# A change to a kernel

A Trainium2 kernel in raw Bass. Each change is traced through the code before it is run; then its result is given, and at the end why.

## The inputs

The reference program's inputs, by name, type and shape:

~~~text
L0_attn_x: float32 [2, 1024, 128]
L0_attn_Wq: float32 [128, 128]
L0_attn_Wk: float32 [128, 128]
L0_attn_Wv: float32 [128, 128]
L0_attn_Wbeta: float32 [128, 32]
L0_attn_bbeta: float32 [32]
L0_attn_Wo: float32 [128, 128]
L0_attn_bo: float32 [128]
L0_attn_ln_gamma: float32 [128]
L0_attn_ln_beta: float32 [128]
L0_ffn_router_w: float32 [8, 128]
L0_ffn_w1: float32 [8, 128, 512]
L0_ffn_w2: float32 [8, 512, 128]
L0_c: float32 [2, 128]
L0_wmod: float32 [128, 768]
~~~

## The kernel

This version passes the check below. Parts that the changes do not touch are left out, as marked.

~~~python
import numpy as np
import concourse.bass as bass
from concourse import mybir
from contextlib import ExitStack
F32 = mybir.dt.float32
BF16 = mybir.dt.bfloat16
U32 = mybir.dt.uint32
ALU = mybir.AluOpType
ACT = mybir.ActivationFunctionType
AX = mybir.AxisListType
P = 128
B, S, DM = 2, 1024, 128
H, DH, C = 16, 8, 2
HC = H * C
ROPE_HALF = DH // 2
NE, FF = 8, 512
TOPK = 2
NTOK = B * S
PAIRS = NTOK * TOPK
CAP = int(1.25 * PAIRS / NE) + 1
LN_EPS = 1e-5
DEN_EPS = 1e-6
LOGIT_MAX = float(np.log(0.999 / 0.001))
TG = 4
GPB = S // (TG * P)
GROUPS = B * GPB
BLK = 32
BPT = P // BLK
SUB = 8
NSUB = BLK // SUB
HG = 4
NHG = H // HG
E1 = DH + 1
HALF = H // 2
SW = HALF * E1
HP = BLK // (C * DH)
PW = HP * E1
NB = TG * BPT
GT = TG * P
RW = DM + 2
CM = CAP - 1
CT = CM // P
ARENA = 21248
ROWS = 12 * 512
FA = (CT + 1) // 2
CH = 1 + FA * P
NHALF = [(0, CH), (CH, CAP - CH)]
FT = FF // P
UPS = [(f, n) for n in range(2) for f in range(FT)]
UPS_A = FT + 1
def last_at(e):
    return CT - 2 if e < NE - 1 else FA - 1
# ... lines 53 to 60 left out
NCONST = _at
WALL = 3 * DM + HC
ROWV = 3 * DM + HC
def constants():
# ... lines 65 to 89 left out
    tab = lambda f: np.tile(f(ang).astype(np.float32).reshape(S // P, P, ROPE_HALF).transpose(1, 0, 2).reshape(P, -1), (1, B))
# ... lines 91 to 94 left out
    g, at = np.divmod(np.arange(GROUPS * TG * TOPK), TG * TOPK)
# ... lines 96 to 99 left out
OUT_ORDER = list(range(GROUPS))
POOL_OUT = OUT_ORDER[1::4]
VECTOR_OUT = [g for g in OUT_ORDER if g not in POOL_OUT]
class Event:
    def __init__(self, sem, per, ahead):
        self.sem, self.per, self.ahead = sem, per, per if ahead else 0
    def now(self, step, k=None):
        return step * self.per + (self.ahead + (self.per if k is None else k))
    def before(self, step, k=None):
        assert self.ahead
        return step * self.per + (self.per if k is None else k)
class Part:
    def __init__(self, g, step, lo, hi, banks):
        self.g, self.step, self.lo, self.hi = g, step, lo, hi
        self.n = hi - lo
        self.tiles = range(lo, hi)
        self.T_y, self.T_o, self.T_n, self.T_l, self.T_h = banks
        self.stats = 2 * (2 * lo + 1) if lo else 0
def program(nc, x_d, wall_d, wo_d, rows_d, rwt_d, w1_d, w2_d, ct_d, wmod_d, const_d, bo_d, out_d):
    x_v = x_d.rearrange("b (g t p) c -> (b g) p t c", t=TG, p=P)
    out_v = out_d.rearrange("b (g t p) c -> (b g) p t c", t=TG, p=P)
    disp_d = nc.dram_tensor("dispatched", [ROWS, RW], F32, kind="Internal").ap()
    pair_d = nc.dram_tensor("pair_out", [PAIRS + NTOK, DM], F32, kind="Internal").ap()
    pair_v = pair_d[0:PAIRS, :].rearrange("(g p n) c -> g p (n c)", g=GROUPS, p=P)
    token_v = pair_d[PAIRS:PAIRS + NTOK, :].rearrange("(g p n) c -> g p (n c)", g=GROUPS, p=P)
    def w1_v(e):
        return w1_d[bass.ds(e, 1), :, :].rearrange("e p f -> p (e f)")
    def w2_v(e):
        return w2_d[bass.ds(e, 1), :, :].rearrange("e (f p) h -> p (e f) h", p=P)
    ctx = ExitStack()
    with ctx:
        def sb(name, shape, dt=F32):
            return ctx.enter_context(nc.sbuf_tensor(name, shape, dt))
        def sem(name):
            return ctx.enter_context(nc.semaphore(name))
# ... lines 135 to 141 left out
        K = {n: const[:, s] for n, s in COL.items()}
# ... lines 143 to 181 left out
        X = sb("X", [P, GROUPS, TG * DM])
# ... lines 183 to 272 left out
        last_id = sb("last_id", [NE, 1])
        last_b = sb("last_b", [NE, 1])
        last_idx = sb("last_idx", [NE, 2], U32)
        ps = ctx.enter_context(nc.psum_tensor("ps", [P, 8, 512], F32))
        S_ps = ps[:, 0:NHG, 0:P]
        D_ps = ps[:, 0:NHG, P:2 * P]
        T4 = ps[:, 4, :]
        T5 = ps[:, 5, :]
        T6 = ps[:, 6, :]
        T7 = ps[:, 7, :]
        O_ps = ps[:, 6, 0:H * E1]
        Z_ps = ps[:, 4, 0:TG * HC]
        T7_top = ps[:, 7, 256:512]
# ... lines 286 to 349 left out
        w_done = event("weights_done", TG, "dve")
# ... lines 351 to 366 left out
        row_done = event("h2_rows", 2, "act")
        s_gated_h, s_resid = sem("gated_h2"), sem("input_with_gated_h2")
        lg_ps = event("logits_ps", 1)
        lg_done = event("logits_done", 1)
# ... lines 371 to 375 left out
        slot_steps = event("slot_steps", 6, "dve")
# ... lines 377 to 401 left out
        s_ys, s_yo = sem("pairs_combined"), sem("out_ready")
        s_pys, s_pyo = sem("pool_pairs_combined"), sem("pool_out_ready")
        s_out = sem("out_written")
        def made(n, a):
            return 2 * (n - 1) + a + 1
        def whole(g):
            return Part(g, g, 0, TG, (T6, T7, T4, T7_top, T4))
        half_a = Part(GROUPS - 1, GROUPS - 1, 0, TG - 1, (T4, T5, T4, T4, T5))
        half_b = Part(GROUPS - 1, GROUPS, TG - 1, TG, (T6, T7, T6, T6, T7))
        def rope_table(name, g, lo, hi):
            v = K[name].rearrange("p (g t d) -> p g t d", g=GROUPS, t=TG)[:, g, lo:hi, :]
            return v.unsqueeze(2).to_broadcast([P, hi - lo, 2 * H, ROPE_HALF])
        def proj_bank(g, t):
            return ps[:, 5 - t % 2 if g else 4 + t % 2, :]
        def row_bank(u, a):
            return ps[:, 6 + (u * CT + a) % 2, :]
        def rows_made(e, a):
            return a + 1 + (a > last_at(e))
# ... lines 420 to 424 left out
        def apart(eng):
            eng.sem_inc(s_apart, 1)
# ... lines 427 to 516 left out
            def rows_of(v, g):
                return v[:, bass.ds(g, 1), :].rearrange("p g (t c) -> p (g t) c", c=DM)
# ... lines 519 to 588 left out
        def _(act):
# ... lines 590 to 592 left out
            def input_inv_std(n, lo, hi):
                act.wait_ge(stats_a.sem, stats_a.now(hi - 2))
                a_.activation(log_ve[:, lo:hi], ve[:, lo:hi], ACT.Ln).then_inc(s_log, 1)
                act.wait_ge(s_log, n)
                a_.activation(rstd[:, lo:hi], log_ve[:, lo:hi], ACT.Exp, scale=-0.5).then_inc(s_rstd, 1)
            def inv_std(p, n):
                at = slice(p.lo, p.hi)
                act.wait_ge(stats_b.sem, stats_b.now(p.g, p.stats + (n + 1) * (2 * p.n + 1)))
                a_.activation(log_ve[:, 0, at], ve[:, 0, at], ACT.Ln).then_inc(log_done.sem, 1)
                act.wait_ge(log_done.sem, log_done.now(p.step, n + 1))
                a_.activation(rstd[:, 0, at], log_ve[:, 0, at], ACT.Exp, scale=-0.5).then_inc(rstd_done.sem, 1)
# ... lines 604 to 606 left out
            def rows_of(v, g):
                return v[:, bass.ds(g, 1), :].rearrange("p g (t c) -> p (g t) c", c=DM)
            def normalised(g):
                act.wait_ge(s_shift, min(g + 1, 3))
                at = bass.ds(g + 1, 1)
                for t in range(TG):
                    a_.activation(n1[:, t, :], rows_of(X, g)[:, t, :], ACT.Identity, bias=shift[:, at, t],
                                  scale=rstd[:, at, t]).then_inc(n1_done.sem, 1)
            def layer_input(g):
                act.wait_ge(n1T.sem, n1T.now(g))
                act.wait_ge(s_modc_sb, 3)
                if g:
                    act.wait_ge(keep_done.sem, keep_done.now(g - 1))
                a_.activation(hT[:], T5 if g else T4, ACT.Identity, bias=modc[:, 0, bass.ds(g, 1)], scale=modc[:, 1, bass.ds(g, 1)]).then_inc(hT_done.sem, 1)
            def projections(g):
                for t in range(TG):
                    act.wait_ge(proj.sem, proj.now(g, t + 1))
                    a_.copy(raw[:, t, :], proj_bank(g, t)[:, 0:3 * DM]).then_inc(raw_done.sem, 1)
            def softplus(g):
                act.wait_ge(zclamp.sem, zclamp.now(g))
                a_.activation(ze[:], zl[:], ACT.Exp, scale=-1.0).then_inc(zexp.sem, 1)
                act.wait_ge(zexp.sem, zexp.now(g))
                a_.activation(rate[:], ze[:], ACT.Ln, bias=1.0).then_inc(rate_done.sem, 1)
            def query_factors(g):
                act.wait_ge(expo_ps.sem, expo_ps.now(g))
                for i in range(NSUB):
                    f = a_.activation(fq[:, :, i], T4[:, 0:TG * HC], ACT.Exp, bias=K["qbias"][:, i:i + 1], scale=-1.0)
                f.then_inc(fq_done.sem, 1)
            def key_factors(g):
                act.wait_ge(expo_ps.sem, expo_ps.now(g))
                for i in range(NSUB):
                    f = a_.activation(fk[:].rearrange("p t h i -> p (t h) i")[:, :, i], T5[:, i * TG * HC:(i + 1) * TG * HC],
                                      ACT.Exp, bias=K["kbias"][:, i:i + 1])
                f.then_inc(fk_done.sem, 1)
            def block_factors(g):
                act.wait_ge(expo_ps.sem, expo_ps.now(g))
                a_.activation(ex[:, TG * HC:3 * TG * HC], T4[:, TG * HC:3 * TG * HC], ACT.Exp, scale=-1.0).then_inc(ex_done.sem, 1)
                if g >= 2:
                    act.wait_ge(st_done.sem, st_done.now(g - 2))
                a_.activation(dec[:, g % 2], T4[:, 3 * TG * HC:3 * TG * HC + TG * 2 * BPT], ACT.Exp, scale=-1.0).then_inc(dec_done.sem, 1)
            def feature_exp(g):
                act.wait_ge(rot_done.sem, rot_done.now(g))
                a_.activation(rexp[:], rot[:], ACT.Exp, bias=one_neg[:]).then_inc(rexp_done.sem, 1)
            def query_factors_T(g):
                act.wait_ge(tfq.sem, tfq.now(g))
                for j in range(HG):
                    f = a_.mul(fqx[:, :, :, j, :].rearrange("p t b s -> p (t b) s"),
                               T5.rearrange("p (n s) -> p n s", s=BLK), K["hmask"][:, j:j + 1])
                f.then_inc(fqx_done.sem, 1)
            def keys_T(g, bank=T4):
                act.wait_ge(tk.sem, tk.now(g))
                a_.copy(kT[:], bank).then_inc(kT_done.sem, 1)
            def values(g):
                act.wait_ge(s_dms, 1)
                act.wait_ge(raw_done.sem, raw_done.now(g))
                if g >= 2:
                    act.wait_ge(att_ps.sem, att_ps.now(g - 2))
                a_.copy(v1[:, g % 2, :, :, 0:DH], raw[:, :, 2 * DM:3 * DM].rearrange("p t (h d) -> p t h d", d=DH)).then_inc(v1_done.sem, 1)
            def block_values(g, lo=0, hi=BPT):
                act.wait_ge(v1_done.sem, v1_done.now(g))
                for j in range(lo, hi):
                    a_.mul(vx[:, g % 2, :, j, :], v1[:, g % 2].rearrange("p t h e -> p t (h e)"), K["blk"][:, j:j + 1]).then_inc(vx_done.sem, 1)
            def queries_T(g):
                for a, bank in enumerate((T4, T5)):
                    act.wait_ge(tqi.sem, tqi.now(g, a + 1))
                    a_.copy(qiT[:, a, :], bank).then_inc(qiT_done.sem, 1)
            def copy_scores(g, t):
                act.wait_ge(scored.sem, scored.now(g, t + 1))
                if t >= 2:
                    act.wait_ge(w_done.sem, w_done.now(g, t - 1))
                else:
                    act.wait_ge(w_done.sem, w_done.before(g, TG - 1 + t))
                a_.copy(s_sb[:, t % 2], S_ps).then_inc(s_copied.sem, 1)
            def output_T(p):
                act.wait_ge(yT_ps.sem, yT_ps.now(p.step))
                a_.copy(yT[:, p.lo * P:p.hi * P], p.T_y[:, p.lo * P:p.hi * P]).then_inc(yT_done.sem, 1)
            def second_input(p):
                act.wait_ge(n2T.sem, n2T.now(p.step))
                at = bass.ds(p.g, 1)
                a_.activation(h2T[:, p.lo * P:p.hi * P], p.T_n[:, p.lo * P:p.hi * P], ACT.Identity, bias=modc[:, 2, at], scale=modc[:, 3, at]).then_inc(h2T_done.sem, 1)
            def pair_rows(p):
                act.wait_ge(h2_ps.sem, h2_ps.now(p.step))
                for k in range(TOPK):
                    a_.copy(row[:, p.g, p.lo:p.hi, k, 0:DM], p.T_h.rearrange("p (t c) -> p t c", c=DM)[:, p.lo:p.hi]).then_inc(row_done.sem, 1)
            def gap(p):
                act.wait_ge(dl_done.sem, dl_done.now(p.step))
                a_.activation(de[:, p.lo:p.hi], dl[:, p.lo:p.hi], ACT.Exp).then_inc(de_done.sem, 1)
# ... lines 694 to 696 left out
                    act.wait_ge(s_bo, 16)
                a_.activation(h_keep[:], hT[:], ACT.Identity, bias=bo_col[:], scale=1.0).then_inc(keep_done.sem, 1)
            def act_body(g, more):
                n = g + 1
                m = g + 2
                if more:
                    projections(n)
                    values(n)
                    block_values(n, 0, 2)
                    feature_exp(n)
                    query_factors(n)
                    block_factors(n)
                copy_scores(g, 2)
                if more:
                    key_factors(n)
                copy_scores(g, 3)
                if more:
                    query_factors_T(n)
                    keys_T(n)
                    block_values(n, 2, BPT)
                    if m < GROUPS:
                        normalised(m)
                    output_T(whole(g))
                    queries_T(n)
                    act.wait_ge(o_ps.sem, o_ps.now(g))
                    kept_input(n)
                    inv_std(whole(g), 0)
                    copy_scores(n, 0)
                    if m < GROUPS:
                        layer_input(m)
                    copy_scores(n, 1)
                    inv_std(whole(g), 1)
                    if m < GROUPS:
                        softplus(m)
                    second_input(whole(g))
                    pair_rows(whole(g))
                    gap(whole(g))
                else:
                    output_T(half_a)
                    inv_std(half_a, 0)
                    inv_std(half_a, 1)
                    second_input(half_a)
                    output_T(half_b)
                    pair_rows(half_a)
                    gap(half_a)
                    inv_std(half_b, 0)
                    inv_std(half_b, 1)
                    second_input(half_b)
                    pair_rows(half_b)
                    gap(half_b)
            normalised(0)
            act.wait_ge(s_ms, 4)
            layer_input(0)
            softplus(0)
            projections(0)
            act.wait_ge(s_const, 16)
            values(0)
            block_values(0, 0, 1)
            feature_exp(0)
            query_factors(0)
            key_factors(0)
# ... lines 758 to 765 left out
            normalised(1)
            act.wait_ge(s_bo, 16)
            kept_input(0)
            layer_input(1)
            input_inv_std(3, 3, GROUPS + 1)
            softplus(1)
            for g in range(GROUPS - 1):
                act_body(g, True)
            act_body(GROUPS - 1, False)
            act.preload_act_table(ACT.Silu)
            for i in range(NE // 2):
                for u in range(2):
                    for k, (f, n) in enumerate(UPS):
                        c0, cn = NHALF[n]
                        act.wait_ge(up_ps[u].sem, up_ps[u].now(i, k + 1))
                        if k == 0:
                            act.wait_ge(r_ps[u].sem, r_ps[u].before(i))
                            act.wait_ge(last_done[u].sem, last_done[u].before(i))
                        a_.activation(hid[:, u, f, c0:c0 + cn], ps[:, k % 4, 0:cn], ACT.Silu).then_inc(hid_done[u].sem, 1)
        @block.vector
        def _(dve):
# ... lines 787 to 809 left out
            def rows_of(v, g):
                return v[:, bass.ds(g, 1), :].rearrange("p g (t c) -> p (g t) c", c=DM)
# ... lines 812 to 821 left out
            def rope_products(g, lo=0, hi=TG):
                dve.wait_ge(raw_done.sem, raw_done.now(g, hi))
                uv = raw[:, lo:hi, 0:2 * DM].rearrange("p t (h r d) -> p t h r d", r=2, d=ROPE_HALF)
                for n, (m_, r, name) in enumerate(((m1, 0, "cos"), (m2, 1, "sin"), (m3, 0, "sin"), (m4, 1, "cos"))):
                    v_.tensor_tensor(m_[:, lo:hi], uv[:, :, :, r, :], rope_table(name, g, lo, hi), ALU.mult).then_inc(rope_a.sem, hi - lo)
                    if n == 3 and hi == TG:
                        block_rates(g)
# ... lines 829 to 832 left out
            def rotated(g):
                dve.wait_ge(rope_a.sem, rope_a.now(g))
                flat = lambda m: m[:].rearrange("p t h d -> p (t h) d")
                rv = rot[:].rearrange("p t h (r d) -> p (t h) r d", d=ROPE_HALF)
                v_.scalar_tensor_tensor(rv[:, :, 0, :], flat(m1), 1.0, flat(m2), ALU.add, ALU.subtract).then_inc(rot_done.sem, 1)
                v_.scalar_tensor_tensor(rv[:, :, 1, :], flat(m3), 1.0, flat(m4), ALU.add, ALU.add).then_inc(rot_done.sem, 1)
            def features(g):
                dve.wait_ge(rexp_done.sem, rexp_done.now(g))
                v_.scalar_tensor_tensor(phi[:].rearrange("p t h d -> p (t h d)"), rexp[:].rearrange("p t h d -> p (t h d)"), 1.0,
                                        rot[:].rearrange("p t h d -> p (t h d)"), ALU.min, ALU.max).then_inc(phi_done.sem, 1)
            def decayed_queries(g):
                dve.wait_ge(phi_done.sem, phi_done.now(g))
                dve.wait_ge(ex_done.sem, ex_done.now(g))
                for t in range(TG):
                    f = ex[:, (TG + t) * HC:(TG + t + 1) * HC].rearrange("p (h c) -> p h c", c=C)
                    v_.tensor_tensor(qi[:, t], phi[:, t, 0:H, :].unsqueeze(2).to_broadcast([P, H, C, DH]),
                                     f.unsqueeze(3).to_broadcast([P, H, C, DH]), ALU.mult).then_inc(qi_done.sem, 1)
            def queries_T(g):
                dve.wait_ge(tq.sem, tq.now(g))
                for j in range(HG):
                    f = v_.tensor_scalar(qx[:, :, :, j, :].rearrange("p t b s -> p (t b) s"),
                                         T4.rearrange("p (n s) -> p n s", s=BLK), K["hmask"][:, j:j + 1], None, ALU.mult)
                f.then_inc(qx_done.sem, 1)
            def factors_T(g, bank=T5):
                dve.wait_ge(tfk.sem, tfk.now(g))
                v_.tensor_copy(fkT[:], bank).then_inc(fkT_done.sem, 1)
            def states(g, t, first=False):
                dve.wait_ge(u_ps.sem, u_ps.now(g, t + 1))
                for j in range(BPT):
                    n = BPT * t + j
                    for a in range(2):
                        if n:
                            dve.wait_ge(st_done.sem, st_done.now(g, made(n, a)))
                        elif first:
                            dve.wait_ge(s_state0, 1)
                            dve.wait_ge(dec_done.sem, dec_done.now(g))
                        else:
                            dve.wait_ge(carry_done.sem, carry_done.now(g - 1))
                            dve.wait_ge(dec_done.sem, dec_done.now(g))
                        if n == NB - 1 and a == 0:
                            dve.wait_ge(sbd_done.sem, sbd_done.now(g, 1))
                        at = (2 * t + a) * BPT + j
                        v_.scalar_tensor_tensor(state[:, (n + 1) % NB, a, :], state[:, n, a, :], dec[:, g % 2, at:at + 1],
                                                U_ps[:, a, j, :], ALU.mult, ALU.add).then_inc(st_done.sem, 1)
            def mask_states(g, t):
                dve.wait_ge(st_done.sem, st_done.now(g, made(BPT * t + BPT - 1, 1)))
                if t >= 2:
                    dve.wait_ge(att_ps.sem, att_ps.now(g, t - 1))
                else:
                    dve.wait_ge(att_ps.sem, att_ps.before(g, TG - 1 + t))
                pairs = [P, BPT * 2, SW // PW, PW]
                v_.tensor_tensor(sbd[:, t % 2].rearrange("p j a (h w) -> p (j a) h w", w=PW),
                                 state[:, BPT * t:BPT * (t + 1)].rearrange("p j a w -> p (j a) w").unsqueeze(2).to_broadcast(pairs),
                                 K["smask"].rearrange("p (h w) -> p h w", w=PW).unsqueeze(1).to_broadcast(pairs), ALU.mult).then_inc(sbd_done.sem, 1)
            def gated(g, t):
                dve.wait_ge(s_copied.sem, s_copied.now(g, t + 1))
                if t >= 2:
                    dve.wait_ge(att_ps.sem, att_ps.now(g, t - 1))
                else:
                    dve.wait_ge(att_ps.sem, att_ps.before(g, TG - 1 + t))
                v_.scalar_tensor_tensor(wts[:, t % 2].rearrange("p (a h) t -> p a (h t)", a=NHG), s_sb[:, t % 2], 0.0,
                                        D_ps, ALU.max, ALU.mult).then_inc(w_done.sem, 1)
            def normed(g, t):
                dve.wait_ge(att_ps.sem, att_ps.now(g, t + 1))
                ov_ = O_ps.rearrange("p (h e) -> p h e", e=E1)
                v_.tensor_scalar(den[:, t, :], ov_[:, :, DH], DEN_EPS, None, ALU.add).then_inc(den_done.sem, 1)
                dve.wait_ge(den_done.sem, den_done.now(g, t + 1))
                v_.reciprocal(rden[:, t, :], den[:, t, :]).then_inc(rden_done.sem, 1)
                dve.wait_ge(rden_done.sem, rden_done.now(g, t + 1))
                v_.tensor_tensor(y[:, t], ov_[:, :, 0:DH], rden[:, t, :].unsqueeze(2).to_broadcast([P, H, DH]), ALU.mult).then_inc(y_done.sem, 1)
            def own_norm(p):
                dve.wait_ge(o_ps.sem, o_ps.now(p.step))
                layernorm(p.T_o.rearrange("p (t c) -> p t c", c=DM), 0, stats_b.sem, stats_b.now(p.g, p.stats), p.lo, p.hi)
                ag = attn_g[:].rearrange("p b g c -> p (b g) c")[:, bass.ds(p.g, 1), :].rearrange("p a c -> p (a c)")
                for t in p.tiles:
                    v_.scalar_tensor_tensor(z3[:, t, :], p.T_o[:, t * P:(t + 1) * P], mv[:, 0, t, 0:1], ag, ALU.subtract, ALU.mult).then_inc(z3_done.sem, 1)
                dve.wait_ge(rstd_done.sem, rstd_done.now(p.step, 1))
                dve.wait_ge(xb_done.sem, xb_done.now(p.g))
                for t in p.tiles:
                    dve.wait_ge(z3_done.sem, z3_done.now(p.g, t + 1))
                    x_ = rows_of(X, p.g)[:, t, :]
                    v_.scalar_tensor_tensor(x_, z3[:, t, :], rstd[:, 0, t:t + 1], x_, ALU.mult, ALU.add).then_inc(x2_done.sem, 1)
            def second_statistics(p):
                layernorm(rows_of(X, p.g), 0, stats_b.sem, stats_b.now(p.g, p.stats + 2 * p.n + 1), p.lo, p.hi,
                          ready=lambda t: (x2_done.sem, x2_done.now(p.g, t + 1)))
            def second_norm(p):
                dve.wait_ge(rstd_done.sem, rstd_done.now(p.step, 2))
                for t in p.tiles:
                    v_.tensor_scalar(n2[:, t, :], rows_of(X, p.g)[:, t, :], mv[:, 0, t, 0:1], rstd[:, 0, t:t + 1], ALU.subtract, ALU.mult).then_inc(n2_done.sem, 1)
            def choice(p):
                at = slice(p.lo, p.hi)
                dve.wait_ge(lg_ps.sem, lg_ps.now(p.step))
                v_.tensor_copy(lg[:, at], p.T_l[:, 0:TG * NE].rearrange("p (t e) -> p t e", e=NE)[:, at]).then_inc(lg_done.sem, 1)
                dve.wait_ge(lg_done.sem, lg_done.now(p.step))
                apart(dve)
                for t in p.tiles:
                    v_.max(mx[:, t, :], lg[:, t, :]).then_inc(mx_done.sem, 1)
                for t in p.tiles:
                    dve.wait_ge(mx_done.sem, mx_done.now(p.g, t + 1))
                    apart(dve)
                    v_.max_index(ix[:, t, :], mx[:, t, :], lg[:, t, :]).then_inc(ix_done.sem, 1)
                v_.tensor_tensor(dl[:, at], mx[:, at, 1], mx[:, at, 0], ALU.subtract).then_inc(dl_done.sem, 1)
                dve.wait_ge(ix_done.sem, ix_done.now(p.g, p.hi))
                v_.tensor_copy(ef[:, at], ix[:, at, 0:TOPK]).then_inc(choice_steps.sem, 1)
                dve.wait_ge(choice_steps.sem, choice_steps.now(p.step, 1))
                v_.tensor_tensor(oh[:, at], K["iota"].unsqueeze(1).unsqueeze(1).to_broadcast([P, p.n, TOPK, NE]),
                                 ef[:, at].unsqueeze(3).to_broadcast([P, p.n, TOPK, NE]), ALU.is_equal).then_inc(choice_steps.sem, 1)
                dve.wait_ge(choice_steps.sem, choice_steps.now(p.step, 2))
                v_.tensor_tensor(msk[:, at], oh[:, at, 0, :], oh[:, at, 1, :], ALU.add).then_inc(choice_steps.sem, 1)
            def counted(p):
                dve.wait_ge(choice_steps.sem, choice_steps.now(p.step, 3))
                v_.tensor_reduce(group_count[:], msk[:, p.lo:p.hi].rearrange("p t e -> p e t"), AX.X, ALU.add).then_inc(count_done.sem, 1)
                dve.wait_ge(count_done.sem, count_done.now(p.step, 1))
                v_.tensor_tensor(pre[:, p.step + 1, :], pre[:, p.step, :], group_count[:], ALU.add).then_inc(count_done.sem, 1)
            def slot(p):
                at = slice(p.lo, p.hi)
                dve.wait_ge(rk_ps.sem, rk_ps.now(p.step))
                rkv = p.T_l[:, 64:64 + TG * NE].rearrange("p (t e) -> p t e", e=NE)
                v_.tensor_tensor(rm[:, at], oh[:, at], rkv[:, at].unsqueeze(2).to_broadcast([P, p.n, TOPK, NE]), ALU.mult).then_inc(slot_steps.sem, 1)
                dve.wait_ge(slot_steps.sem, slot_steps.now(p.step, 1))
                v_.tensor_reduce(rk[:, at], rm[:, at], AX.X, ALU.add).then_inc(slot_steps.sem, 1)
                dve.wait_ge(slot_steps.sem, slot_steps.now(p.step, 2))
                v_.tensor_scalar(ov[:, at], rk[:, at], float(CAP), 1e6, ALU.is_ge, ALU.mult).then_inc(slot_steps.sem, 1)
                v_.scalar_tensor_tensor(sl[:, at], ef[:, at], float(CAP), rk[:, at], ALU.mult, ALU.add).then_inc(slot_steps.sem, 1)
                dve.wait_ge(slot_steps.sem, slot_steps.now(p.step, 4))
                v_.tensor_tensor(idx[:, p.g, at], sl[:, at], ov[:, at], ALU.add).then_inc(idx_done.sem, 1)
            def weights(p):
                at = slice(p.lo, p.hi)
                dve.wait_ge(de_done.sem, de_done.now(p.step))
                v_.tensor_scalar(dp[:, at], de[:, at], 1.0, None, ALU.add).then_inc(slot_steps.sem, 1)
                dve.wait_ge(slot_steps.sem, slot_steps.now(p.step, 5))
                w_ = row[:, p.g, at, :, DM + 1]
                v_.reciprocal(w_[:, :, 0], dp[:, at]).then_inc(wrow_done.sem, 1)
                dve.wait_ge(wrow_done.sem, wrow_done.now(p.step, 1))
                v_.tensor_tensor(w_[:, :, 1], w_[:, :, 0], de[:, at], ALU.mult).then_inc(wrow_done.sem, 1)
                v_.scalar_tensor_tensor(shifted[:, at], ef[:, at], float(NE - 1), id_table("to_token", p), ALU.is_equal, ALU.mult).then_inc(slot_steps.sem, 1)
                dve.wait_ge(slot_steps.sem, slot_steps.now(p.step, 6))
                v_.tensor_tensor(row[:, p.g, at, :, DM:DM + 1].bitcast(U32).rearrange("p t k o -> p t (k o)"), shifted[:, at],
                                 id_table("pid", p), ALU.add).then_inc(prow_done.sem, 1)
# ... lines 972 to 999 left out
            def dve_body(g, more):
# ... lines 1001 to 1003 left out
                if more:
                    rope_products(n, 0, TG // 2)
                normed(g, 0)
                if more:
                    rope_products(n, TG // 2, TG)
                    rotated(n)
                states(g, 2)
                if more:
                    features(n)
                gated(g, 2)
                mask_states(g, 2)
                normed(g, 1)
                states(g, 3)
                mask_states(g, 3)
                gated(g, 3)
                if more:
                    queries_T(n)
                    normed(g, 2)
                    decayed_queries(n)
                    factors_T(n)
                    dve.wait_ge(st_done.sem, st_done.now(g))
                    v_.tensor_scalar(state[:, 0], state[:, 0], K["keep"][:, bass.ds(n, 1)], None, ALU.mult).then_inc(carry_done.sem, 1)
                    normed(g, 3)
                    own_norm(whole(g))
                    gated(n, 0)
                    states(n, 0)
                    second_statistics(whole(g))
                    mask_states(n, 0)
                    gated(n, 1)
                    if m < GROUPS:
                        clipped_logits(m)
                    states(n, 1)
                    second_norm(whole(g))
                    mask_states(n, 1)
                    choice(whole(g))
                    slot(whole(g))
                    weights(whole(g))
                    counted(whole(g))
                else:
                    normed(g, 2)
                    own_norm(half_a)
                    normed(g, 3)
                    second_statistics(half_a)
                    second_norm(half_a)
                    choice(half_a)
                    own_norm(half_b)
                    second_statistics(half_b)
                    slot(half_a)
                    second_norm(half_b)
                    counted(half_a)
                    weights(half_a)
                    choice(half_b)
                    slot(half_b)
                    weights(half_b)
            statistics(0)
            dve.wait_ge(s_c, 16)
            v_.tensor_scalar(c_s[:], cT[:], -80.0, None, ALU.max).then_inc(s_cs, 1)
            dve.wait_ge(s_ce, 1)
# ... lines 1062 to 1214 left out
        def _(pe):
# ... lines 1216 to 1227 left out
            def tr(out, in_, **kw):
                return nc.tensor.transpose(out, in_, ident[0:in_.shape[0], 0:in_.shape[0]])
            def keep_streaming(bank, n):
                for _ in range(n):
                    mm(bank.rearrange("p (n c) -> p n c", c=P), ident_b[:], later_b[:].unsqueeze(1).to_broadcast([P, 4, P]), start=True, stop=True)
# ... lines 1233 to 1245 left out
            def project(g, lo, hi):
                for t in range(lo, hi):
                    if t >= 2:
                        pe.wait_ge(raw_done.sem, raw_done.now(g, t - 1))
                    elif t and g < 2:
                        pe.wait_ge(zclamp.sem, zclamp.now(g))
                    elif t and g >= 2:
                        pe.wait_ge(row_done.sem, row_done.now(g - 2))
                    mm(proj_bank(g, t)[:, 0:3 * DM], hT[:, t * P:(t + 1) * P], wall[:, 0:3 * DM], start=True, stop=True).then_inc(proj.sem, 1)
            def exponents(g):
                pe.wait_ge(raw_done.sem, raw_done.now(g))
                pe.wait_ge(rate_done.sem, rate_done.now(g))
                rv = rate[:].rearrange("p t h -> p (t h)")
                mm(T4[:, 448:448 + BPT], rv, K["blk"], start=True, stop=True).then_inc(sum_ps.sem, 1)
                for i in range(NSUB):
                    f = mm(T5[:, i * TG * HC:(i + 1) * TG * HC], K["gk"][:, i * P:(i + 1) * P], rv, start=True, stop=True)
                f.then_inc(expo_ps.sem, 1)
                pe.wait_ge(sums_done.sem, sums_done.now(g))
                for i, n in enumerate(("own", "cq", "ck")):
                    mm(T4[:, i * TG * HC:(i + 1) * TG * HC], K[n], rv, start=True, stop=True)
                mm(T4[:, 3 * TG * HC:3 * TG * HC + TG * 2 * BPT], K["spread"], sums[:].rearrange("p a b -> p (a b)"),
                   start=True, stop=True).then_inc(expo_ps.sem, 1)
# ... lines 1268 to 1290 left out
            def decayed_query_T(g):
                pe.wait_ge(qi_done.sem, qi_done.now(g))
                pe.wait_ge(kT_done.sem, kT_done.now(g))
                pe.wait_ge(fkT_done.sem, fkT_done.now(g))
                for a in range(2):
                    for t in range(TG):
                        f = tr(ps[:, 4 + a, t * P:(t + 1) * P], qi[:, t, a * HALF:(a + 1) * HALF].rearrange("p h c d -> p (h c d)"))
                    f.then_inc(tqi.sem, 1)
            def attention(g, t):
                pe.wait_ge(y_done.sem, y_done.now(g, t) if t else y_done.before(g))
                pe.wait_ge(w_done.sem, w_done.now(g, t + 1))
                apart(pe)
                for h in range(H):
                    for j in range(BPT):
                        r = slice(j * BLK, (j + 1) * BLK)
                        mm(O_ps[r, h * E1:(h + 1) * E1], wts[r, t % 2, h, :], v1[r, g % 2, t, h, :], start=(h == 0), stop=False,
                           skip_group_check=True, tile_position=(j * BLK, j * BLK))
                if t == 0:
                    pe.wait_ge(qiT_done.sem, qiT_done.now(g))
                pe.wait_ge(sbd_done.sem, sbd_done.now(g, t + 1))
                for j in range(BPT):
                    for a in range(2):
                        f = mm(O_ps[j * BLK:(j + 1) * BLK, a * SW:(a + 1) * SW], qiT[:, a, t * P + j * BLK:t * P + (j + 1) * BLK],
                               sbd[:, t % 2, j, a, :], start=False, stop=True, skip_group_check=True, tile_position=(0, j * BLK))
                f.then_inc(att_ps.sem, 1)
            def adds(g, t, first=False):
                if t:
                    pe.wait_ge(st_done.sem, st_done.now(g, 2 * t * BPT))
                    if t == 2 and g:
                        pe.wait_ge(slot_steps.sem, slot_steps.before(g, 1))
                else:
                    if not first:
                        pe.wait_ge(z3_done.sem, z3_done.now(g - 1))
                    pe.wait_ge(vx_done.sem, vx_done.now(g))
                    pe.wait_ge(ks_done.sem, ks_done.now(g))
                for a in range(2):
                    for c in range(HALF // HP):
                        h = a * HALF + c * HP
                        f = mm(U_ps[c * 32:(c + 1) * 32, a, :, :], ks[:, t, h:h + HP].rearrange("p h c d -> p (h c d)"),
                               vx[:, g % 2, t, :, h * E1:h * E1 + PW], start=True, stop=True, tile_position=(0, c * 32))
                f.then_inc(u_ps.sem, 1)
            def scores(g, t):
                pe.wait_ge(w_done.sem, w_done.now(g, t) if t else w_done.before(g))
                apart(pe)
                def head_groups(w, j, st, mv_, **kw):
                    at = w * P
                    for hg in range(NHG):
                        r = slice(hg * 32, hg * 32 + 32)
                        f = mm(ps[j * BLK:(j + 1) * BLK, hg, at:at + P], st(r), mv_(r),
                               skip_group_check=True, tile_position=(hg * 32, j * BLK), **kw)
                    return f
                for hg in range(NHG):
                    mm(ps[:, hg, 0:P], ident_b[:], later_b[:], start=True, stop=False, skip_group_check=True)
                keys = lambda v, j: (lambda r: v[r, t * P + j * BLK:t * P + (j + 1) * BLK])
                queries = lambda v, j: (lambda r: v[r, t, j].rearrange("p h s -> p (h s)"))
                for j in range(BPT):
                    head_groups(0, j, keys(kT, j), queries(qx, j), start=False, stop=True)
                for j in range(BPT):
                    f = head_groups(1, j, keys(fkT, j), queries(fqx, j), start=True, stop=True)
                f.then_inc(scored.sem, 1)
# ... lines 1351 to 1353 left out
            def output_T(p):
                pe.wait_ge(y_done.sem, y_done.now(p.g, p.hi))
                for t in p.tiles:
                    f = tr(p.T_y[:, t * P:(t + 1) * P], y[:, t].rearrange("p h d -> p (h d)"))
                f.then_inc(yT_ps.sem, 1)
            def input_back(p):
                if p.T_o is T7:
                    pe.wait_ge(st_done.sem, st_done.now(p.g))
                pe.wait_ge(keep_done.sem, keep_done.now(p.g))
                for t in p.tiles:
                    mm(p.T_o[:, t * P:(t + 1) * P], h_keep[:, t * P:(t + 1) * P], ident, start=(t == p.lo), stop=False,
                       is_transpose=True, skip_group_check=True)
            def out_project(p):
                pe.wait_ge(yT_done.sem, yT_done.now(p.step))
                for t in p.tiles:
                    f = mm(p.T_o[:, t * P:(t + 1) * P], yT[:, t * P:(t + 1) * P], wo[:], start=False, stop=True,
                           skip_group_check=True)
                f.then_inc(o_ps.sem, 1)
            def second_T(p):
                for t in p.tiles:
                    pe.wait_ge(n2_done.sem, n2_done.now(p.g, t + 1))
                    f = tr(p.T_n[:, t * P:(t + 1) * P], n2[:, t, :])
                f.then_inc(n2T.sem, 1)
            def route(p):
                pe.wait_ge(h2T_done.sem, h2T_done.now(p.step))
                for t in p.tiles:
                    f = mm(p.T_l[:, t * NE:(t + 1) * NE], h2T[:, t * P:(t + 1) * P], rwt[:], start=True, stop=True)
                f.then_inc(lg_ps.sem, 1)
                for t in p.tiles:
                    f = tr(p.T_h[:, t * P:(t + 1) * P], h2T[:, t * P:(t + 1) * P])
                f.then_inc(h2_ps.sem, 1)
            def ranks(p):
                pe.wait_ge(lg_done.sem, lg_done.now(p.step))
                pe.wait_ge(choice_steps.sem, choice_steps.now(p.step, 3))
                if p.step:
                    pe.wait_ge(count_done.sem, count_done.now(p.step - 1))
                at = lambda t: p.T_l[:, 64 + t * NE:64 + p.hi * NE]
                mm(at(p.lo), tri_b[:], msk[:, p.lo:p.hi].rearrange("p t e -> p (t e)"), start=True, stop=False, skip_group_check=True)
                for t in range(p.lo, p.hi - 1):
                    mm(at(t + 1).rearrange("p (t e) -> p t e", e=NE), ones_b[:],
                       msk[:, t:t + 1, :].to_broadcast([P, p.hi - t - 1, NE]), start=False, stop=False, skip_group_check=True)
                mm(at(p.lo).rearrange("p (t e) -> p t e", e=NE), ones_b[:],
                   pre[:, p.step:p.step + 1, :].to_broadcast([P, p.n, NE]), start=False, stop=True, skip_group_check=True).then_inc(rk_ps.sem, 1)
            def pe_body(g, more):
                n, m = g + 1, g + 2
                if more:
                    project(n, 1, TG)
                adds(g, 2)
                scores(g, 2)
                if more:
                    exponents(n)
                attention(g, 1)
                adds(g, 3)
                scores(g, 3)
                if more:
                    query_T(n)
                    attention(g, 2)
                    key_T(n)
                    attention(g, 3)
                    input_back(whole(g))
                    output_T(whole(g))
                    decayed_query_T(n)
                    out_project(whole(g))
                    scores(n, 0)
                    pe.wait_ge(qiT_done.sem, qiT_done.now(n))
                    if m < GROUPS:
                        norm_T(m)
                    keep_streaming(T6, 3)
                    adds(n, 0)
                    keep_streaming(T6, 3)
# ... lines 1424 to 1430 left out
                        pe.wait_ge(zclamp.sem, zclamp.now(m))
                    keep_streaming(T4, 2)
                    second_T(whole(g))
                    if m < GROUPS:
                        project(m, 0, 1)
                    pe.wait_ge(w_done.sem, w_done.now(n, 2))
                    keep_streaming(ps[:, 0, :], 2)
                    route(whole(g))
                    if m == GROUPS:
                        keep_streaming(ps[:, 0, :], 3)
                    ranks(whole(g))
                else:
                    pe.wait_ge(row_done.sem, row_done.before(g))
                    attention(g, 2)
                    input_back(half_a)
                    pe.wait_ge(w_done.sem, w_done.now(g))
                    keep_streaming(ps[:, 0, :], 4)
                    output_T(half_a)
                    attention(g, 3)
                    out_project(half_a)
                    second_T(half_a)
                    input_back(half_b)
                    output_T(half_b)
                    route(half_a)
                    out_project(half_b)
                    ranks(half_a)
# ... lines 1457 to 1570 left out
_OUT = ((B, S, DM), "float32")
def kernel(**inputs):
# ... lines 1573 to 1590 left out
    args = [nc.dram_tensor(n, v.shape, mybir.dt.from_np(v.dtype), kind="ExternalInput").ap() for n, v in arrays.items()]
    out = nc.dram_tensor("out", _OUT[0], F32, kind="ExternalOutput").ap()
# ... lines 1593 to 1596 left out
~~~

## The check

Each version is built for the chip and then run in the instruction-level simulator with its race detector on. The run must end, and the outputs must be finite and agree with the reference within bounds. A version can fail by a data race, a semaphore race, a deadlock, NaN or inf, wrong values, a read of memory that it has not written, or a refusal by the build. The simulator fills memory that was never written with NaN and refuses most reads of bytes that still belong to an earlier tile.

## Change 1, to the kernel above

~~~diff
--- before.py
+++ after.py
@@ -113,7 +113,7 @@
         self.g, self.step, self.lo, self.hi = g, step, lo, hi
         self.n = hi - lo
         self.tiles = range(lo, hi)
-        self.T_y, self.T_o, self.T_n, self.T_l, self.T_h = banks
+        self.T_y, self.T_o, self.T_n, self.T_l, self.T_h, self.T_r = banks
         self.stats = 2 * (2 * lo + 1) if lo else 0
 def program(nc, x_d, wall_d, wo_d, rows_d, rwt_d, w1_d, w2_d, ct_d, wmod_d, const_d, bo_d, out_d):
     x_v = x_d.rearrange("b (g t p) c -> (b g) p t c", t=TG, p=P)
@@ -276,6 +276,7 @@
         ps = ctx.enter_context(nc.psum_tensor("ps", [P, 8, 512], F32))
         S_ps = ps[:, 0:NHG, 0:P]
         D_ps = ps[:, 0:NHG, P:2 * P]
+        T0 = ps[:, 0, :]
         T4 = ps[:, 4, :]
         T5 = ps[:, 5, :]
         T6 = ps[:, 6, :]
@@ -405,9 +406,9 @@
         def made(n, a):
             return 2 * (n - 1) + a + 1
         def whole(g):
-            return Part(g, g, 0, TG, (T6, T7, T4, T7_top, T4))
-        half_a = Part(GROUPS - 1, GROUPS - 1, 0, TG - 1, (T4, T5, T4, T4, T5))
-        half_b = Part(GROUPS - 1, GROUPS, TG - 1, TG, (T6, T7, T6, T6, T7))
+            return Part(g, g, 0, TG, (T6, T7, T4, T7_top, T0, T0))
+        half_a = Part(GROUPS - 1, GROUPS - 1, 0, TG // 2, (T4, T5, T4, T4, T5, T4))
+        half_b = Part(GROUPS - 1, GROUPS, TG // 2, TG, (T6, T7, T6, T6, T7, T6))
         def rope_table(name, g, lo, hi):
             v = K[name].rearrange("p (g t d) -> p g t d", g=GROUPS, t=TG)[:, g, lo:hi, :]
             return v.unsqueeze(2).to_broadcast([P, hi - lo, 2 * H, ROPE_HALF])
@@ -618,8 +619,8 @@
                 if g:
                     act.wait_ge(keep_done.sem, keep_done.now(g - 1))
                 a_.activation(hT[:], T5 if g else T4, ACT.Identity, bias=modc[:, 0, bass.ds(g, 1)], scale=modc[:, 1, bass.ds(g, 1)]).then_inc(hT_done.sem, 1)
-            def projections(g):
-                for t in range(TG):
+            def projections(g, lo, hi):
+                for t in range(lo, hi):
                     act.wait_ge(proj.sem, proj.now(g, t + 1))
                     a_.copy(raw[:, t, :], proj_bank(g, t)[:, 0:3 * DM]).then_inc(raw_done.sem, 1)
             def softplus(g):
@@ -700,22 +701,23 @@
                 n = g + 1
                 m = g + 2
                 if more:
-                    projections(n)
+                    projections(n, 1, TG)
                     values(n)
                     block_values(n, 0, 2)
+                copy_scores(g, 2)
+                if more:
                     feature_exp(n)
                     query_factors(n)
                     block_factors(n)
-                copy_scores(g, 2)
-                if more:
+                    copy_scores(g, 3)
                     key_factors(n)
-                copy_scores(g, 3)
-                if more:
                     query_factors_T(n)
                     keys_T(n)
                     block_values(n, 2, BPT)
                     if m < GROUPS:
                         normalised(m)
+                    if g:
+                        gap(whole(g - 1))
                     output_T(whole(g))
                     queries_T(n)
                     act.wait_ge(o_ps.sem, o_ps.now(g))
@@ -729,10 +731,14 @@
                     if m < GROUPS:
                         softplus(m)
                     second_input(whole(g))
+                    if m < GROUPS:
+                        projections(m, 0, 1)
                     pair_rows(whole(g))
-                    gap(whole(g))
+                    if m == GROUPS:
+                        gap(whole(g))
                 else:
                     output_T(half_a)
+                    copy_scores(g, 3)
                     inv_std(half_a, 0)
                     inv_std(half_a, 1)
                     second_input(half_a)
@@ -748,7 +754,7 @@
             act.wait_ge(s_ms, 4)
             layer_input(0)
             softplus(0)
-            projections(0)
+            projections(0, 0, TG)
             act.wait_ge(s_const, 16)
             values(0)
             block_values(0, 0, 1)
@@ -769,6 +775,7 @@
             layer_input(1)
             input_inv_std(3, 3, GROUPS + 1)
             softplus(1)
+            projections(1, 0, 1)
             for g in range(GROUPS - 1):
                 act_body(g, True)
             act_body(GROUPS - 1, False)
@@ -919,10 +926,12 @@
                 dve.wait_ge(rstd_done.sem, rstd_done.now(p.step, 2))
                 for t in p.tiles:
                     v_.tensor_scalar(n2[:, t, :], rows_of(X, p.g)[:, t, :], mv[:, 0, t, 0:1], rstd[:, 0, t:t + 1], ALU.subtract, ALU.mult).then_inc(n2_done.sem, 1)
-            def choice(p):
+            def kept_logits(p):
                 at = slice(p.lo, p.hi)
                 dve.wait_ge(lg_ps.sem, lg_ps.now(p.step))
                 v_.tensor_copy(lg[:, at], p.T_l[:, 0:TG * NE].rearrange("p (t e) -> p t e", e=NE)[:, at]).then_inc(lg_done.sem, 1)
+            def choice(p):
+                at = slice(p.lo, p.hi)
                 dve.wait_ge(lg_done.sem, lg_done.now(p.step))
                 apart(dve)
                 for t in p.tiles:
@@ -947,7 +956,7 @@
             def slot(p):
                 at = slice(p.lo, p.hi)
                 dve.wait_ge(rk_ps.sem, rk_ps.now(p.step))
-                rkv = p.T_l[:, 64:64 + TG * NE].rearrange("p (t e) -> p t e", e=NE)
+                rkv = p.T_r[:, 64:64 + TG * NE].rearrange("p (t e) -> p t e", e=NE)
                 v_.tensor_tensor(rm[:, at], oh[:, at], rkv[:, at].unsqueeze(2).to_broadcast([P, p.n, TOPK, NE]), ALU.mult).then_inc(slot_steps.sem, 1)
                 dve.wait_ge(slot_steps.sem, slot_steps.now(p.step, 1))
                 v_.tensor_reduce(rk[:, at], rm[:, at], AX.X, ALU.add).then_inc(slot_steps.sem, 1)
@@ -1007,23 +1016,32 @@
                 if more:
                     rope_products(n, TG // 2, TG)
                     rotated(n)
+                    gated(g, 2)
                 states(g, 2)
                 if more:
                     features(n)
-                gated(g, 2)
+                else:
+                    gated(g, 2)
                 mask_states(g, 2)
                 normed(g, 1)
+                if more:
+                    gated(g, 3)
+                    queries_T(n)
                 states(g, 3)
                 mask_states(g, 3)
-                gated(g, 3)
                 if more:
-                    queries_T(n)
                     normed(g, 2)
                     decayed_queries(n)
                     factors_T(n)
                     dve.wait_ge(st_done.sem, st_done.now(g))
                     v_.tensor_scalar(state[:, 0], state[:, 0], K["keep"][:, bass.ds(n, 1)], None, ALU.mult).then_inc(carry_done.sem, 1)
+                    if g:
+                        choice(whole(g - 1))
                     normed(g, 3)
+                    if g:
+                        slot(whole(g - 1))
+                        weights(whole(g - 1))
+                        counted(whole(g - 1))
                     own_norm(whole(g))
                     gated(n, 0)
                     states(n, 0)
@@ -1035,16 +1053,20 @@
                     states(n, 1)
                     second_norm(whole(g))
                     mask_states(n, 1)
-                    choice(whole(g))
-                    slot(whole(g))
-                    weights(whole(g))
-                    counted(whole(g))
+                    kept_logits(whole(g))
+                    if m == GROUPS:
+                        choice(whole(g))
+                        slot(whole(g))
+                        weights(whole(g))
+                        counted(whole(g))
                 else:
+                    gated(g, 3)
+                    own_norm(half_a)
                     normed(g, 2)
-                    own_norm(half_a)
-                    normed(g, 3)
                     second_statistics(half_a)
                     second_norm(half_a)
+                    normed(g, 3)
+                    kept_logits(half_a)
                     choice(half_a)
                     own_norm(half_b)
                     second_statistics(half_b)
@@ -1052,6 +1074,7 @@
                     second_norm(half_b)
                     counted(half_a)
                     weights(half_a)
+                    kept_logits(half_b)
                     choice(half_b)
                     slot(half_b)
                     weights(half_b)
@@ -1249,8 +1272,6 @@
                         pe.wait_ge(raw_done.sem, raw_done.now(g, t - 1))
                     elif t and g < 2:
                         pe.wait_ge(zclamp.sem, zclamp.now(g))
-                    elif t and g >= 2:
-                        pe.wait_ge(row_done.sem, row_done.now(g - 2))
                     mm(proj_bank(g, t)[:, 0:3 * DM], hT[:, t * P:(t + 1) * P], wall[:, 0:3 * DM], start=True, stop=True).then_inc(proj.sem, 1)
             def exponents(g):
                 pe.wait_ge(raw_done.sem, raw_done.now(g))
@@ -1317,7 +1338,7 @@
                 if t:
                     pe.wait_ge(st_done.sem, st_done.now(g, 2 * t * BPT))
                     if t == 2 and g:
-                        pe.wait_ge(slot_steps.sem, slot_steps.before(g, 1))
+                        pe.wait_ge(lg_done.sem, lg_done.now(g - 1))
                 else:
                     if not first:
                         pe.wait_ge(z3_done.sem, z3_done.now(g - 1))
@@ -1387,7 +1408,7 @@
                 pe.wait_ge(choice_steps.sem, choice_steps.now(p.step, 3))
                 if p.step:
                     pe.wait_ge(count_done.sem, count_done.now(p.step - 1))
-                at = lambda t: p.T_l[:, 64 + t * NE:64 + p.hi * NE]
+                at = lambda t: p.T_r[:, 64 + t * NE:64 + p.hi * NE]
                 mm(at(p.lo), tri_b[:], msk[:, p.lo:p.hi].rearrange("p t e -> p (t e)"), start=True, stop=False, skip_group_check=True)
                 for t in range(p.lo, p.hi - 1):
                     mm(at(t + 1).rearrange("p (t e) -> p t e", e=NE), ones_b[:],
@@ -1399,21 +1420,30 @@
                 if more:
                     project(n, 1, TG)
                 adds(g, 2)
+                pe.wait_ge(row_done.sem, row_done.before(g))
+                if g == GROUPS - 1:
+                    pe.wait_ge(slot_steps.sem, slot_steps.now(g - 1, 1))
                 scores(g, 2)
                 if more:
                     exponents(n)
                 attention(g, 1)
-                adds(g, 3)
-                scores(g, 3)
                 if more:
+                    scores(g, 3)
+                    adds(g, 3)
                     query_T(n)
                     attention(g, 2)
+                    pe.wait_ge(w_done.sem, w_done.now(g))
+                    keep_streaming(T0, 3)
                     key_T(n)
                     attention(g, 3)
                     input_back(whole(g))
                     output_T(whole(g))
+                    if g:
+                        ranks(whole(g - 1))
                     decayed_query_T(n)
                     out_project(whole(g))
+                    if g:
+                        pe.wait_ge(slot_steps.sem, slot_steps.now(g - 1, 1))
                     scores(n, 0)
                     pe.wait_ge(qiT_done.sem, qiT_done.now(n))
                     if m < GROUPS:
@@ -1434,20 +1464,22 @@
                     if m < GROUPS:
                         project(m, 0, 1)
                     pe.wait_ge(w_done.sem, w_done.now(n, 2))
-                    keep_streaming(ps[:, 0, :], 2)
+                    keep_streaming(ps[:, 1, :], 2)
                     route(whole(g))
                     if m == GROUPS:
-                        keep_streaming(ps[:, 0, :], 3)
-                    ranks(whole(g))
+                        keep_streaming(ps[:, 1, :], 3)
+                        pe.wait_ge(row_done.sem, row_done.now(g))
+                        ranks(whole(g))
                 else:
-                    pe.wait_ge(row_done.sem, row_done.before(g))
+                    adds(g, 3)
+                    input_back(half_a)
+                    output_T(half_a)
+                    scores(g, 3)
+                    out_project(half_a)
                     attention(g, 2)
-                    input_back(half_a)
                     pe.wait_ge(w_done.sem, w_done.now(g))
                     keep_streaming(ps[:, 0, :], 4)
-                    output_T(half_a)
                     attention(g, 3)
-                    out_project(half_a)
                     second_T(half_a)
                     input_back(half_b)
                     output_T(half_b)
~~~

### Trace

1. Hunks in diff order.
 - `Part` gains a sixth bank, `T_r`, and `T0 = ps[:, 0, :]` is named.
 - `whole` has T_l in T7_top, and T_h and T_r in T0. half_a now holds tiles 0..1 and half_b tiles 2..3.
 - ACT: `projections` takes a range. Tile 0 of group m is copied one body earlier. `copy_scores`, `gap` and `feature_exp` move.
 - DVE: `kept_logits` is split from `choice`. `slot` reads T_r. `choice`, `slot`, `weights` and `counted` of g-1 run in body g. `gated(g, 2)`, `gated(g, 3)` and `queries_T(n)` move up.
 - PE: the row_done wait leaves `project`. `adds` waits on lg_done instead of slot_steps. `ranks` writes T_r and moves one body later. `scores(g, 3)` precedes `adds(g, 3)`. New waits are on row_done, slot_steps and w_done. The last body is reordered.

2. Sizes. GROUPS = 2*2 = 4, TG = 4. The last body is g = 3, with steps 3 (half_a) and 4 (half_b). For half_b, `self.stats = 2 * (2 * lo + 1)` is 10, and half_a adds 2*(2*2+1) = 10 before it. The total of 20 equals the former 14 + 6. Counts by `p.g` (mx_done, z3_done, n2_done) continue at tile 2. These agree.

3. Can `route(whole(g))` overwrite bank 0 while scores are still being read? Its transposes write T0[0:512], over S_ps and D_ps of bank 0. PE first passes `pe.wait_ge(w_done.sem, w_done.now(n, 2))`. gated(n, 1) reads D_ps and itself waits on s_copied(n, 2). Both readers are finished, and the next scores call comes later on PE.

4. Can `scores(g, 2)` overwrite T0 before ACT has copied it in pair_rows(g-1)? `row_done.before(g)` is 2g+2 with 2 ahead, the value after pair_rows(g-1). For g = 0 it is the initial 2; for g = 3 it is 8, meaning groups 0, 1 and 2. The wait stands ahead of scores(g, 2), so this read is ordered.

5. Delayed ranks, middle trip g = 1. PE has passed `w_done.now(g)` before `keep_streaming(T0, 3)`, so scores(1, 3) is consumed. It then runs attention(1, 3), output_T(1) and ranks(0), which starts afresh at T0[64:96]. DVE `slot(0)` waits on rk_ps(0) and reads `p.T_r[:, 64:96]`. Before scores(2, 0), PE waits on `slot_steps.now(0, 1)` = 7, met by the rm product, which is the only reader of T0 there. The bank is quiet on both sides.

6. At g = 2, m == GROUPS, there are two ranks calls: ranks(1) as above, and ranks(2) at the end of the body. The second follows `row_done.now(2)`, so pair_rows(2) has left T0. Body 3 waits on `slot_steps.now(2, 1)` before scores(3, 2). Both uses are covered.

7. T7: `adds(g, 2)` writes its own bank area, U_ps, whose definition is unseen, while the logits sit in T7_top. The replaced wait is `lg_done.now(g - 1)`. The only DVE reader of T7_top is now kept_logits, whose copy increments lg_done. input_back(g) into T7 follows on PE and waits on st_done(g). Moving ranks to T0 removed the other reader, so dropping slot_steps leaves nothing open here.

8. Removed wait in `project`: for t = 1 and g >= 2, bank 4 was guarded by row_done because T_h was T4. Now T4 carries second_T output, read by second_input(g-1). route(g-1) waited on h2T_done earlier in PE order, so project(n, 1, TG) comes after that read. Z_ps was read before `zclamp.now(m)`, which PE also waited on. The removal is justified.

9. Does the early copy of `raw[:, 0]` for m overwrite data of n? DVE rope_products(n) reads raw, and rotated(n) waits on all of rope_a. ACT passed `feature_exp(n)` on rot_done(n) in the same body, and values(n) is ACT's own earlier read, followed by a v1_done wait. PE project(m, 0, 1) is issued before route(g), whereas ACT waits for it only after second_input(g), which needs second_T alone. There is neither an overwrite nor a cycle. At the prologue, `projections(1, 0, 1)` directly precedes the old first copy, so that order is unchanged.

10. Could ACT's gap(g-1) block something choice(g-1) needs? choice follows factors_T(n), decayed_queries(n) and normed(g, 2). Their ACT inputs (fexp, ex, fk, fqx, kT) are all issued before gap. output_T(g) and queries_T(n) come after gap and are not needed by choice. weights(g-1) waits on de_done after slot, and gap needs only dl_done. The chain is acyclic.

11. Body middle, g = 0. DVE runs rotated(1), gated(0, 2), states, features, mask_states, normed(0, 1), gated(0, 3), queries_T(1), states(0, 3). PE runs scores 2, exponents(1), attention 1, scores 3, adds 3, query_T(1), attention 2. gated(0, 3) needs scores 3, then copy_scores 3 on ACT after block_factors(1), fed by exponents(1). queries_T(1) needs query_T, after adds 3, whose st_done 24 comes from states(0, 2). Every wait points earlier. qx and fqx are rewritten only after scored(g, 4) was observed through gated and copy_scores, so the old scores have read them.

12. Buffers held longer: lg is rewritten by kept_logits(g) after choice(g-1) on the same queue, with ix_done waited between. msk is rewritten by choice(g) after slot(g-1) waited on rk_ps(g-1). row and idx are indexed by p.g. For pre, ranks waits on count_done(p.step - 1), and counted(g-2) ran a body earlier. de and dl turn over only after weights waited. All are ordered.

13. Last body. PE: adds 3, input_back(half_a) into T5, output_T(half_a) into T4, scores 3, out_project(half_a), attention 2, attention 3. Both halves of the T5 group use bank 5, and nothing starts a new group there between them, so accumulation holds. output_T(half_a) needs y_done(3, 2) from normed(3, 1). ACT copies yT, then scores 3, then inv_std. DVE gated(3, 3) precedes own_norm(half_a), whose o_ps is issued before attention 2. normed(3, 2) then frees attention 3, and normed(3, 3) precedes kept_logits(half_a), so PE's output_T(half_b) ahead of route(half_a) is fed. This completes.

14. Banks of the halves: half_b's output_T uses T6[256:512] after y_done(3, 4), past the O_ps reads. T7 input_back waits on st_done(3). route(half_a) writes T5 after own_norm(half_a) through n2_done. ranks(half_a) writes T4[64:80], with lg_done(3) waited first. `slot` slices the same columns. No collision appears.

15. Pool's body, which scatters rows and decays keys, is left out, as are lines 1424 to 1430. Rows(g-1) now become ready one body later. Printed DVE work before weights(g-1) shows no visible need of a Pool result queued behind them, since ks_done(n) is needed only by the later adds(n, 0) and xb_done by own_norm after slot. That cannot be proved from the page.

16. Weighing: no fault is met in printed lines. The riskiest new access is the shared T0: h2 transposes, delayed ranks and scores. It is closed by `row_done.before(g)` and `slot_steps.now(g - 1, 1)`. The residual risk is a deadlock through unseen Pool order. The forecast is a pass.

Verdict before the run: it passes the check (chance of passing: 77 in 100).

### Result

The version passed the check. It also gave the right result on a Trainium2 chip.

## Why change 1 passed

A near version failed with a data race:

~~~text
PsumBankConflict: PSUM bank conflict (core 0): PE WRITE(ps) and the earlier Activation READ(ps) both use PSUM bank 0, partitions 0-31, and nothing orders them: the earlier instruction is Activation instruction #187 and engine PE is only synchronized with Activation instructions through #185.
Prior Instruction I-934 : ACT TensorCopy out=[dt.float32@row_set+2210:[[4160, 128], [260, 4], [1, 128]]] in=[dt.float32@ps_set:[[4096, 128], [1, 512]]]  update:S[h2_rows]++1
[cut]
~~~

From that version to this one:

~~~diff
--- before.py
+++ after.py
@@ -1469,4 +1469,5 @@
                     if m == GROUPS:
                         keep_streaming(ps[:, 1, :], 3)
+                        pe.wait_ge(row_done.sem, row_done.now(g))
                         ranks(whole(g))
                 else:
~~~

The tightest place is bank 0 at g = 2. The change gives `whole` T0 for both T_h and T_r. `route(whole(g))` puts the h2 transposes there, ACT's `pair_rows` copies them out, and `ranks` then writes T0[64:96].

For groups 0 and 1, ranks runs a body later, after `pe.wait_ge(row_done.sem, row_done.before(g))`. For group 2 it follows route in the same body. Its own waits, lg_done, choice_steps and count_done, come from DVE and say nothing of ACT's copies. The added `pe.wait_ge(row_done.sem, row_done.now(g))` needs 2*2+2+2 = 8: two ahead, plus two copies for each of groups 0, 1 and 2.

The near version lacks only that line. Its message names an ACT read of all 512 columns of the first bank, updating `h2_rows`. The output offset 2210 is 2*1040 + 130: group 2, k = 1, the second pair_rows copy. PE was synchronized only through #185, likely second_input(2), seen through h2T_done. The PE write is not printed; the first matmul of ranks(2) is likely.

The rule comes from the message and the Trainium skill's PSUM page: engines must be ordered by bank and quadrant, so reading other columns does not help.

The trace in hindsight. The forecast was right. Step 6 decided it: the second ranks call at g = 2 "follows `row_done.now(2)`", exactly the line whose absence failed; step 16 named T0 as the risk but listed `row_done.before(g)` and `slot_steps.now(g - 1, 1)`, not this wait.

Two slips. Step 7 calls kept_logits the only DVE reader of T7_top; `own_norm(whole(g))` also reads those columns, as part of T7, but it comes before kept_logits of the same group in DVE's order, so the conclusion stands. Step 10 lists "fexp"; the printed name is `rexp`, and the conclusion stands.

Recounted and holding: stats 10 + 10 = 20, slot_steps 7, row_done 8, st_done 24, T4[64:80], T6[256:512].

Step 7 rested on the unseen U_ps, step 8 partly on the cut lines around the zclamp wait, step 15 on the unseen Pool body. The result settles step 15's deadlock doubt: the simulator run ended, and the chip gave the right result.

To carry over. When a change makes two PSUM results share a bank, check for every path, the special last trip included, that the writer is ordered behind the other engine's last read of the first result; waits on a third engine's steps cover it only where those steps are themselves ordered behind that read, as `w_done` is through `s_copied` in step 3, and disjoint columns do not help.
